# A change to a kernel

A Trainium2 kernel in raw Bass. Each change is traced through the code before it is run; then its result is given, and at the end why.

## The inputs

From the reference program:

~~~python
kernel_name = 'mk_metaformer_d1_conv_nhwc256_r4_1f0901'
~~~

The reference program's inputs, by name, type and shape:

~~~text
x: float32 [1, 128, 32, 64]
L0_conv_protein_pair: float32 [1, 128, 128, 64]
L0_conv_compound_pair: float32 [1, 32, 32, 64]
L0_conv_z_mask: float32 [1, 128, 32, 1]
L0_conv_ln_w: float32 [64]
L0_conv_ln_b: float32 [64]
L0_conv_lnc_w: float32 [32]
L0_conv_lnc_b: float32 [32]
L0_conv_g1_w: float32 [32, 64]
L0_conv_g1_b: float32 [32]
L0_conv_g2_w: float32 [32, 64]
L0_conv_g2_b: float32 [32]
L0_conv_l1_w: float32 [32, 64]
L0_conv_l1_b: float32 [32]
L0_conv_l2_w: float32 [32, 64]
L0_conv_l2_b: float32 [32]
L0_conv_eg_w: float32 [64, 64]
L0_conv_eg_b: float32 [64]
L0_conv_las_w: float32 [64, 32]
L0_conv_las_b: float32 [64]
L0_ffn_W_gat: float32 [64, 16]
L0_ffn_att_src: float32 [4, 4]
L0_ffn_att_dst: float32 [4, 4]
L0_ffn_b_gat: float32 [16]
L0_ffn_ln_gamma: float32 [16]
L0_ffn_ln_beta: float32 [16]
L0_ffn_W1: float32 [4, 64, 128]
L0_ffn_b1: float32 [4, 128]
L0_ffn_W2: float32 [4, 128, 64]
L0_ffn_b2: float32 [4, 64]
L0_ffn_edge_index: int32 [2, 262144]
~~~

## The kernel

This version passes the check below. Parts that the changes do not touch are left out, as marked.

~~~python
from contextlib import ExitStack
import concourse.bass as bass
from concourse import mybir
from concourse.alu_op_type import AluOpType as ALU
F32 = mybir.dt.float32
BF16 = mybir.dt.bfloat16
I32 = mybir.dt.int32
ACT = mybir.ActivationFunctionType
AX = mybir.AxisListType
P = 128
NC = 32
E = 64
C = 32
NODES = P * NC
LAST = NODES - 1
HEADS, EXPERTS = 4, 4
HF = HEADS * EXPERTS
ROW = HF + 2 * HEADS
HIDDEN = 2 * E
EDGES = 262144
EC = EDGES // P
OWNED = NC * NODES
NONE = -1.0e30
FOLDS = (1024, 512, 256, 128)
TAKES = (16, 24, 32, 48)
LIST = FOLDS[-1] + sum(TAKES)
SLOTS = 176
# ... lines 28 to 38 left out
PAIRS = OHC // 2
REP = 32
FIRST_K = 64
PAIRS_F = EXPERTS * 4
PARTS = (0, 112, 152, SLOTS)
SOMETIMES = (160, 168)
OUT_PARTS = (0, 11, 21, NC)
COUNT_FROM = PAIRS_F - OHB
KNOW_MORE_AT = COUNT_FROM
EARLY_W, LATE_W = 3 * E + E + 10 * E + 4 * E + 4 + NC + 4 * E, 7 * HF + EXPERTS * (HIDDEN + E + 2)
# ... lines 49 to 54 stand in the diff
    def up(self):
        self.n += 1
        return 1
def build(nc, x, pp, comp, edges, early, late, out,
          force_general=False):
    ctx = ExitStack()
    def sb(name, shape, dt=F32):
        return ctx.enter_context(nc.sbuf_tensor(name, shape, dt))
    def sem(name):
        return ctx.enter_context(nc.semaphore(name))
    node_rows = nc.dram_tensor("node_rows", (NODES, ROW), F32, kind="Internal").ap()
    slot_rows = nc.dram_tensor("slot_rows", (P * SLOTS, ROW), F32, kind="Internal").ap()
    feat_dram = nc.dram_tensor("feat_dram", (P, FEATS * LIST), BF16, kind="Internal").ap()
    state_rows = nc.dram_tensor("state_rows", (NODES, ROW), F32, kind="Internal").ap()
    stage_a = sb("stage_a", [P, 16384])
    stage_b = sb("stage_b", [P, EXPERTS * NC * E])
    stage_c = sb("stage_c", [P, 6400])
    def carve(region, dt=F32):
        at = [0]
        def take(*shape):
            n = 1
            for d in shape:
                n *= d
            words = n if dt == F32 or dt == I32 else n // 2
            ap = region[:, at[0]:at[0] + words]
            at[0] += words
            assert at[0] <= region.shape[1]
            if dt != F32:
                ap = ap.bitcast(dt)
            if len(shape) == 1:
                return ap
            names = "abcd"[:len(shape)]
            sizes = {c: d for c, d in zip(names, shape)}
            return ap.rearrange(f"p ({' '.join(names)}) -> p {' '.join(names)}", **sizes)
        return take
    a1 = carve(stage_a)
    tiles = a1(TILES, E)
    ppc = a1(C, P)
    squares_a = a1(GT * E)
    seg = carve(stage_a, BF16)(NC, SLOTS)
    onehot = carve(stage_a, BF16)(2, 2, 64, OHC)
    a4 = carve(stage_a, I32)
    gen_dst, gen_src = a4(EC), a4(EC)
    gen_keys, gen_plain = (stage_a[:, n * EC:(n + 1) * EC] for n in (2, 3))
    a5 = carve(stage_a[:, 4 * EC:16384])
    same = a5(P)
    earlier = a5(P)
    others = a5(HEADS, P)
    notsame, first_of = a5(P), a5(P)
    src_row, dst_row, old_row, new_row = a5(ROW), a5(ROW), a5(ROW), a5(ROW)
    payload = a5(HEADS + HF)
    escore, emax, expo = a5(HEADS), a5(HEADS), a5(2, HEADS)
# ... lines 107 to 114 stand in the diff
    b1_ = carve(stage_b)
    sig = b1_(NC, 2 * E)
    ab = b1_(NC, E)
    abT = b1_(8, P)
    nb = b1_(NC, C)
    ab2 = nb.rearrange("p j c -> p (j c)").rearrange("p (c k) -> p c k", k=NC)
    yexp = carve(stage_b)(EXPERTS, NC, E)
    edst, esrc = stage_c[:, 0:EC].bitcast(I32), stage_c[:, EC:2 * EC].bitcast(I32)
    gath = carve(stage_c)(SLOTS, ROW)
    c1b_ = carve(stage_c, BF16)
    feats = c1b_(FEATS, LIST)
    turned_feats = c1b_(P // RPT, LIST)
    c1_ = carve(stage_c[:, FEATS * LIST:SLOTS * ROW])
    coll = c1_(Y2)
    keyi = carve(stage_c[:, FEATS * LIST:], I32)(5, LIST)
    clamped = carve(stage_c[:, SLOTS * ROW:6400])(EC)
    assert FEATS * LIST + 5 * LIST <= SOMETIMES[0] * ROW
    c2_ = carve(stage_c[:, SLOTS * ROW:6400])
    wgt = c2_(HEADS, SLOTS)
    carry = c2_(HEADS, SLOTS)
    c3_ = carve(stage_c[:, SLOTS * ROW:6400])
    agg_in = c3_(NC, ROW)
    fin = c3_(8, NC, HEADS)
    ident = sb("ident", [P, P])
    owner_w = sb("owner_w", [P, RPT, P], BF16)
    row_w = sb("row_w", [P, P], BF16)
    row_block = sb("row_block", [P, RPT])
    coef = sb("coef", [P, 7])
    feat_i = sb("feat_i", [P, 2], I32)
    ones_col = sb("ones_col", [P, P])
    iota_j = sb("iota_j", [P, NC])
    iota_i = sb("iota_i", [P, NC], I32)
# ... lines 147 to 153 stand in the diff
    parts = sb("parts", [3, 2, 4 * E], BF16)
    ones_row = sb("ones_row", [3, P], BF16)
    before = sb("before", [P, EXPERTS, EXPERTS])
    bias1 = sb("bias1", [3, 4 * E])
    beta_mean = sb("beta_mean", [P, EXPERTS])
    early_w, late_w = sb("early_w", [P, EARLY_W]), sb("late_w", [P, LATE_W])
    ew, lw = carve(early_w[:, :]), carve(late_w[:, :])
    wT, lasT = ew(3 * E), ew(E)
    bdz, bdp, bdcp = ew(2, 3 * E), ew(2, E), ew(2, E)
    scaled = early_w[:, 4 * E:4 * E + 10 * E]
    bdlas, affine, mask, bias_in = ew(4, E), ew(4), ew(NC), ew(4 * E)[0:3, :]
# ... lines 165 to 167 left out
    stats = sb("stats", [P, 5 * TILES])
    tsum, tmean, tssq, tstd, trstd = (stats[:, n * TILES:(n + 1) * TILES] for n in range(5))
    xr = sb("xr", [P, 4, XT])
    tT = sb("tT", [P, 2, 4, P])
    psig = sb("psig", [P, 2, 8, C])
    cpw = sb("cpw", [P, 8, C])
    bdc = sb("bdc", [P, 8, 4, NC])
    nstat = sb("nstat", [P, 6, NC])
    xn = sb("xn", [P, NC, E])
    xnT = sb("xnT", [P, NC // 2, P])
    rows = sb("rows", [P, NC, ROW])
    last_row = sb("last_row", [P, ROW])
    number_i, outer_i, middle_i, inner_i = (xnT[:, n, :].bitcast(I32) for n in range(4))
    outer_f, middle_f, inner_f, square_f, square_2, square_3, pf = (xnT[:, n, :] for n in range(4, 11))
    work = xn[:, :, :].rearrange("p j e -> p (j e)")
    ccand = stats[:, 0:W3]
    left = clamped
    hp1, hq1 = work[:, 0:1024], work[:, 1024:2048]
    hp2, hq2, hr, fs = (left[:, 512 * n:512 * (n + 1)] for n in range(4))
    hx, fy = work[:, 0:512], work[:, 512:1024]
    hq3, hx1, fx2 = (work[:, 1024 + 256 * n:1280 + 256 * n] for n in range(3))
    hm, hn = left[:, 0:256], left[:, 256:512]
    hb, hz, fw, fc = (left[:, 512 + 128 * n:640 + 128 * n] for n in range(4))
    CLAMPED_TAKES = ((fc, 40), (fw, 16), (fx2, 24), (fy, 32), (fs, 8))
    cidx = work[:, W3:2 * W3].bitcast(I32)
    cdigit = work[:, 0:W3].bitcast(I32)
    hi16, lo16 = work[:, 2 * W3:5 * W3 // 2].bitcast(BF16), work[:, W3:3 * W3 // 2].bitcast(BF16)
# ... lines 195 to 201 left out
    counts = sb("counts", [P, 5])
# ... lines 203 to 228 left out
    pair_ps = bank[4][:, 0:P]
    per_key_ps = bank[4][:, P:P + 64]
    vec, act_, pe_, pool_ = sem("vec"), sem("act"), sem("pe"), sem("pool")
    x_in, edges_in, comp_in, params_in = (sem(n) for n in ("x_in", "edges_in", "comp_in", "params_in"))
    pp_in = [sem(f"pp_in{n}") for n in range(P // GT)]
    consts = sem("consts")
    bias_made, bias_copied, weights_scaled = sem("bias_made"), sem("bias_copied"), sem("weights_scaled")
    diagonals_zero = sem("diagonals_zero")
    summed, centered, squared, sumsq, normed = sem("summed"), sem("centered"), sem("squared"), sem("sumsq"), sem("normed")
# ... lines 238 to 244 stand in the diff
    x1_ready, xn_centered, xn_squared, xn_sumsq, xn_std, xn_ready, gat_done, rows_ready, rows_stored, last_in = (
        sem(n) for n in ("x1_ready", "xn_centered", "xn_squared", "xn_sumsq", "xn_std", "xn_ready", "gat_done",
                         "rows_ready", "rows_stored", "last_in"))
    keys_ready, keys_counted, feats_ready, feats_stored, feats_in, shown, keys_taken = (
        sem(n) for n in ("keys_ready", "keys_counted", "feats_ready", "feats_stored", "feats_in", "shown",
                         "keys_taken"))
    seg_ready, dslot_done = sem("seg_ready"), sem("dslot_done")
    more_ready, more_summed, more_known, gathered_more, last_gathered = (
        sem(n) for n in ("more_ready", "more_summed", "more_known", "gathered_more", "last_gathered"))
    clamped_parts = sem("clamped_parts")
    numbers, row_weights = sem("numbers"), sem("row_weights")
    missing_ready, missing_summed, flag_ready, idx_ready, tails_ready, head_started = (
        sem(n) for n in ("missing_ready", "missing_summed", "flag_ready", "idx_ready", "tails_ready", "head_started"))
    gathered = [sem(f"gathered{n}") for n in range(len(PARTS) - 1)]
    onehots_ready, hist_used, hist_copied, hist_summed, counting_ready = (
        sem(n) for n in ("onehots_ready", "hist_used", "hist_copied", "hist_summed", "counting_ready"))
    exps_wanted, exps_done, slots_ready, slots_stored, tails_in = (
        sem(n) for n in ("exps_wanted", "exps_done", "slots_ready", "slots_stored", "tails_in"))
# ... lines 263 to 266 left out
    groups = [(0, GT), (GT, GT), (XT, CT)] + [(XT + CT + GT * n, GT) for n in range(P // GT)]
# ... lines 268 to 271 left out
    NX, NCP, NPR, NLAS = NC // 2, 1, P // 8, NC // 8
# ... lines 273 to 283 left out
    def project_bank(n):
        return bank[2 + n % 4 if n < NX else 2 + n % 2]
    EARLY = NX + NCP + 8
# ... lines 287 to 295 left out
    def _(sp):
        sp.dma_start(esrc, edges[0].rearrange("(p c) -> p c", p=P)).then_inc(edges_in, 16)
        sp.dma_start(edst, edges[1].rearrange("(p c) -> p c", p=P)).then_inc(edges_in, 16)
        sp.dma_start(xin[:, :, :], x.rearrange("a i j e -> (a i) j e")).then_inc(x_in, 16)
        sp.dma_start(early_w[:, :], early).then_inc(params_in, 16)
        sp.dma_start(tiles[:, XT:XT + CT, :],
                     comp.rearrange("a j k e -> (a j k) e").rearrange("(t p) e -> p t e", p=P)).then_inc(comp_in, 16)
        for n in range(P // GT):
            sp.dma_start(tiles[:, XT + CT + GT * n:XT + CT + GT * (n + 1), :],
                         pp[0, GT * n:GT * (n + 1), :, :].rearrange("i k e -> k i e")).then_inc(pp_in[n], 16)
# ... lines 306 to 313 left out
        sp.dma_start(last_row[:, :], node_rows[LAST, :].partition_broadcast(P)).then_inc(last_in, 16)
        for n, (a, b) in enumerate(zip(PARTS, PARTS[1:])):
# ... lines 316 to 318 left out
        with sp.If(sp.value_load(flag[0:1, 0:1], min_val=0, max_val=1) > 0):
# ... lines 320 to 324 left out
            sp.wait_ge(gen_written, 16 * EC)
            sp.wait_ge(gen_state, 16)
            sp.dma_start(agg_in.rearrange("p j r -> p (j r)"), state_rows.rearrange("(p j) r -> p (j r)", p=P)) \
                .then_inc(gen_back, 16)
        for n, (a, b) in enumerate(zip(OUT_PARTS, OUT_PARTS[1:])):
            if b < NC:
                sp.wait_ge(out_ready, n + 1)
            else:
                sp.wait_ge(out_last_ready, 1)
            sp.dma_start(out[0, :, a:b, :], xin[:, a:b, :]).then_inc(out_stored, 16)
        sp.wait_ge(out_stored, 16 * (len(OUT_PARTS) - 1))
    @block.gpsimd
# ... lines 337 to 343 stand in the diff
        g.dma_start(late_w[:, :], late).then_inc(late_in, 16)
        g.memset(ident[:, :], 0.0).then_inc(pool_, t.up())
        g.memset(ones_col[:, :], 1.0).then_inc(pool_, t.up())
        g.memset(ones_row[:, :], 1.0).then_inc(pool_, t.up())
        g.memset(eps[:, 0:1], 1e-6).then_inc(pool_, t.up())
        g.memset(eps[:, 1:2], 1e-5).then_inc(pool_, t.up())
        g.iota(iota_i[:, :], [[1, NC]], base=0, channel_multiplier=0).then_inc(pool_, t.up())
        g.iota(own_i[:, :], [[0, 1]], base=0, channel_multiplier=SLOTS).then_inc(pool_, t.up())
        g.memset(row_block[:, :], 1.0).then_inc(pool_, t.up())
        g.memset(before[:, :, :], 0.0).then_inc(pool_, t.up())
        pool.wait_ge(pool_, t.n)
        g.affine_select(out=ident[:, :], in_=ident[:, :], compare_op=ALU.not_equal, fill=1.0, base=0,
                        pattern=[[-1, P]], channel_multiplier=1).then_inc(pool_, t.up())
        g.tensor_copy(iota_j[:, :], iota_i[:, :]).then_inc(pool_, t.up())
        g.tensor_copy(own[:, :], own_i[:, :]).then_inc(pool_, t.up())
        for e in range(1, EXPERTS):
            g.memset(before[:, e, 0:e], 1.0).then_inc(pool_, t.up())
        pool.wait_ge(pool_, t.n)
        for sign, base in ((1, 0), (-1, FEATS - 1)):
            g.affine_select(out=row_block[:, :], in_=row_block[:, :], compare_op=ALU.is_ge, fill=0.0, base=base,
                            pattern=[[-sign * FEATS, RPT]], channel_multiplier=sign).then_inc(pool_, t.up())
            pool.wait_ge(pool_, t.n)
        pool.wait_ge(row_weights, 1)
        g.tensor_tensor(owner_w[:, :, :], row_w[:, :].unsqueeze(1).to_broadcast([P, RPT, P]), wide(row_block[:, :], P),
                        ALU.mult).then_inc(pool_, t.up())
        pool.wait_ge(pool_, t.n)
        g.tensor_tensor(same_pair[:, :].rearrange("p (u v) -> p u v", v=2),
                        ident[:, 0:P:2].unsqueeze(2).to_broadcast([P, 64, 2]),
                        ident[:, 1:P:2].unsqueeze(2).to_broadcast([P, 64, 2]), ALU.add).then_inc(pool_, t.up())
        g.iota(count_i[:, :], [[1, 64]], base=FIRST_K, channel_multiplier=0).then_inc(pool_, t.up())
# ... lines 374 to 384 stand in the diff
            part = tiles[:, a:a + m, :]
            g.tensor_scalar(tmean[:, a:a + m], tsum[:, a:a + m], 1.0 / E, None, ALU.mult).then_inc(pool_, t.up())
            pool.wait_ge(pool_, t.n)
            g.tensor_tensor(part, xin[:, a:a + m, :] if a < XT else part, wide(tmean[:, a:a + m], E), ALU.subtract) \
# ... lines 389 to 405 stand in the diff
                        ALU.mult).then_inc(masked_ab, 1)
        g.tensor_tensor(ab[:, :, 0:C], ab[:, :, 0:C], wide(mask[:, :], C), ALU.mult).then_inc(masked_ab, 1)
        g.tensor_tensor(sig[:, :, E:2 * E], sig[:, :, E:2 * E], wide(mask[:, :], E), ALU.mult).then_inc(masked_ab, 1)
        pool.wait_ge(blocks_done, 2)
        g.tensor_copy(count_k, count_i[:, :].unsqueeze(2).to_broadcast([P, 64, REP])).then_inc(counting_ready, 1)
        g.memset(gath[:, SOMETIMES[0]:SLOTS, :], 0.0).then_inc(pool_, t.up())
        pool.wait_ge(pool_, t.n)
        pool.wait_ge(rows_stored, 16)
        for n, (a, b) in enumerate(zip(PARTS, PARTS[1:])):
# ... lines 415 to 421 left out
        for n, (a, b) in enumerate(zip(SOMETIMES, SOMETIMES[1:] + (SLOTS,))):
# ... lines 423 to 436 left out
        with pool.If(pool.value_load(flag[0:1, 0:1], min_val=0, max_val=1) > 0):
# ... lines 438 to 443 left out
            with pool.Fori(0, EC) as step:
                pool.wait_ge(gen_idx, step + 1)
                pool.sem_inc(gen_tick)
                for n, (row, table, col) in enumerate(((src_row, node_rows, 1), (dst_row, node_rows, 2),
# ... lines 448 to 453 left out
                g.indirect_dma_start(out=state_rows[:, :],
                                     out_offset=bass.IndirectOffsetOnAxis(ap=gi[:, 3:4], axis=0), in_=new_row,
                                     in_offset=None, bounds_check=NODES - 1, oob_is_err=False).then_inc(gen_written, 16)
# ... lines 457 to 461 left out
        for e in range(EXPERTS):
            g.tensor_tensor(yexp[:, e, js, :], yexp[:, e, js, :], wide(fin[:, 3, js, e], E), ALU.mult).then_inc(pool_, t.up())
        for e in range(EXPERTS):
            pool.wait_ge(pool_, t.n - (3 if e == 0 else 0))
            g.tensor_tensor(xin[:, js, :], xin[:, js, :], yexp[:, e, js, :], ALU.add) \
                .then_inc(*((out_last_ready, 1) if e == 3 else (pool_, t.up())))
    @block.scalar
    def _(act):
        a_ = nc.scalar
        t = Tally(act_)
        def square(n):
            a, m = groups[n]
            act.wait_ge(centered, n + 1)
            if n >= 2:
                act.wait_ge(sumsq, n - 1)
            a_.activation(v3(squares[n % 2][:, 0:m * E], E), tiles[:, a:a + m, :], ACT.Square).then_inc(squared, 1)
        def copy_turned(n, dst):
            act.wait_ge(turned, n + 1)
            a_.activation(dst, v3(bank[n % 2][:, :], P), ACT.Copy).then_inc(copied, 1)
        def copy_tile(n):
            if n >= 2:
                act.wait_ge(projected, 4 * (n - 1) if n - 2 < 4 else (NX + NCP if n - 2 == 4 else NX + NCP + n - 6))
            copy_turned(n, tT[:, n % 2])
        def sigmoid(n):
            act.wait_ge(projected, n + 1)
            ps = project_bank(n)
            if n < NX:
                a_.activation(sig[:, x_tiles(n), :], v3(ps[:, 0:6 * E], 3 * E)[:, :, E:3 * E], ACT.Sigmoid) \
                    .then_inc(sigmoided, 1)
            else:
# ... lines 492 to 518 stand in the diff
            else:
                if n in (5, 7):
# ... lines 521 to 529 stand in the diff
            act.wait_ge(bank_read, NX + 1)
            act.wait_ge(diagonals_zero, 1)
            for r in range(4):
                for c4 in range(4):
                    ins = a_.activation(bdc[C * c4:C * (c4 + 1), :, c4, r:NC:4],
                                        cpw[C * r:C * (r + 1), :, c4:C:4].rearrange("k t g -> k g t"), ACT.Copy)
            ins.then_inc(bdc_ready, 1)
        def pair_bank(n):
            sigmoid(n)
            k = n - NX - NCP
            if -1 <= k < NPR - 2:
                copy_tile(k + 7)
        for n in range(NX, EARLY):
            pair_bank(n)
            if n == NX:
                compound_diagonals()
        n = 5 + NPR
        for m in range(SHOWS):
            if m % BANK_EVERY == 0 and EARLY + m // BANK_EVERY < NX + NCP + NPR:
                pair_bank(EARLY + m // BANK_EVERY)
            elif m == AT_TURN_AB:
                for b in range(2):
                    copy_turned(n + b, abT[:, 4 * b:4 * b + 4, :])
            elif m == AT_CENTER + 2:
                act.wait_ge(nb_centered, 2)
                a_.activation(squares[0], nb.rearrange("p j c -> p (j c)"), ACT.Square).then_inc(nb_squared, 1)
            elif m == AT_SUMSQ + 2:
                act.wait_ge(nb_sumsq, 1)
                a_.activation(nstat[:, 2], nstat[:, 1], ACT.Sqrt, bias=eps[:, 1:2], scale=1.0 / C).then_inc(nb_std, 1)
            elif m in (AT_TOKENS + 2, AT_TOKENS + 3):
                act.wait_ge(xn_centered, 1)
                b = m - AT_TOKENS - 2
                a_.activation(v3(squares[b], E), xn[:, 16 * b:16 * b + 16, :], ACT.Square).then_inc(xn_squared, 1)
            elif m == AT_TURN_NB + 1:
                act.wait_ge(projected, NX + NCP + NPR)
# ... lines 565 to 567 left out
        a_.activation(nstat[:, 2], nstat[:, 1], ACT.Sqrt, bias=eps[:, 1:2], scale=1.0 / E).then_inc(xn_std, 1)
# ... lines 569 to 572 left out
        def gelu(k):
# ... lines 574 to 576 left out
            for q in range(2):
                a_.activation(hids[k % 2][:, q].rearrange("p t n -> p (t n)"), bank[q][:, :], ACT.Gelu,
                              bias=b1s[:, k // 4:k // 4 + 1]).then_inc(gelued, 1)
        def copy_yt(k):
# ... lines 581 to 583 left out
            a_.activation(yt[:, k % 2], bank[2][:, :], ACT.Identity, bias=b2s[:, k // 4:k // 4 + 1]).then_inc(yt_copied, 1)
        def copy_y(k):
            e, b = k // 4, k % 4
            act.wait_ge(y_turned, k + 1)
            a_.activation(yexp[:, e, 8 * b:8 * b + 8, :], v3(bank[3][:, :], E), ACT.Copy).then_inc(y_copied, 1)
        def exponentials(n):
            a, b = PARTS[n], PARTS[n + 1]
            act.wait_ge(exps_wanted, n + 1)
            for what in (carry, wgt):
                a_.activation(what[:, :, a:b], what[:, :, a:b], ACT.Exp).then_inc(exps_done, 1)
# ... lines 594 to 605 left out
        with act.If(act.value_load(flag[0:1, 0:1], min_val=0, max_val=1) > 0):
            with act.Fori(0, EC) as step:
                act.wait_ge(gen_exp, step + 1)
                a_.activation(expo, expo, ACT.Exp).then_inc(gen_exped, 1)
        act.wait_ge(fin_wanted, 1)
        a_.activation(fin[:, 0:3], fin[:, 0:3], ACT.Exp).then_inc(fin_done, 1)
        act.wait_ge(fin_wanted, 2)
        a_.activation(nstat[:, 2], nstat[:, 1], ACT.Sqrt, bias=eps[:, 1:2], scale=1.0 / HF).then_inc(fin_done, 1)
        act.wait_ge(fin_wanted, 3)
        a_.activation(fin[:, 3], fin[:, 3], ACT.Exp).then_inc(fin_done, 1)
    @block.tensor
    def _(pe):
# ... lines 618 to 620 left out
        pe.wait_ge(params_in, 16)
        p_.matmul(bank[7][0:3, 0:3 * E], affine[0:E, 1:2].to_broadcast([E, 3]), wT[0:E, :], start=True, stop=True)
        p_.matmul(bank[7][0:3, 3 * E:4 * E], affine[0:C, 3:4].to_broadcast([C, 3]), lasT[0:C, :], start=True, stop=True).then_inc(bias_made, 1)
        def turn(n, sources):
            if n >= 2:
                pe.wait_ge(copied, n - 1)
            for m, src in enumerate(sources):
# ... lines 628 to 667 left out
        pe.wait_ge(weights_scaled, 2)
# ... lines 669 to 677 left out
        project_comp(NX, 0)
        turn_tiles(6)
        def protein(n):
            k = n - NX - NCP
# ... lines 682 to 685 left out
        for n in range(NX + NCP, EARLY):
# ... lines 687 to 697 left out
        def project_last(m):
            if m == 0:
                pe.wait_ge(copied, n + 4)
            k = NX + NCP + NPR + m
# ... lines 702 to 705 left out
            for h in range(2):
                g = 2 * m + h
                mm = p_.matmul(ps[:, 4 * E * h:4 * E * (h + 1)], tT[:, g // 4, g % 4, :],
                               bdlas.rearrange("p a b -> p (a b)"), start=False, stop=True, skip_group_check=True)
            mm.then_inc(projected, 1)
        for m in range(SHOWS):
            if m == 0:
                pe.wait_ge(feats_in, 16)
            if m < 2:
                pe.wait_ge(bank_read, NX - 1 + m)
# ... lines 716 to 722 left out
            if m % BANK_EVERY == 0 and EARLY + m // BANK_EVERY < NX + NCP + NPR:
                protein(EARLY + m // BANK_EVERY)
            elif m == AT_TURN_AB - 1:
# ... lines 726 to 729 left out
            elif AT_BLOCKS <= m < AT_BLOCKS + 8 * BLOCK_EVERY and (m - AT_BLOCKS) % BLOCK_EVERY == 0:
                if m == AT_BLOCKS:
                    pe.wait_ge(bdc_ready, 1)
                    pe.wait_ge(masked_ab, 2)
                    pe.wait_ge(bank_read, NX + NCP + NPR)
                    pe.wait_ge(copied, n + 2)
                blocks((m - AT_BLOCKS) // BLOCK_EVERY)
            elif m == AT_TURN_NB:
# ... lines 738 to 741 left out
            elif m in AT_LAS:
# ... lines 743 to 785 left out
        pe.wait_ge(bank_read, NX + NCP + NPR + NLAS)
# ... lines 787 to 805 left out
        p_.matmul(bank[5][:, 0:1], ones_col[:, :], counts[:, 2:3], start=True, stop=False)
        p_.matmul(bank[5][:, 0:1], ones_col[:, :], counts[:, 4:5], start=False, stop=True).then_inc(missing_summed, 1)
        pe.wait_ge(flag_ready, 1)
        with pe.If(pe.value_load(flag[0:1, 0:1], min_val=0, max_val=1) > 0):
            pe.wait_ge(y_copied, PAIRS_F)
            with pe.Fori(0, EC) as step:
# ... lines 812 to 821 left out
    def _(dve):
        v = nc.vector
        t = Tally(vec)
        def total(n):
            a, m = groups[n]
            if n == 0:
                dve.wait_ge(x_in, 16)
            elif n == 2:
                dve.wait_ge(comp_in, 16)
            elif n > 2:
                dve.wait_ge(pp_in[n - 3], 16)
            src = xin[:, a:a + m, :] if a < XT else tiles[:, a:a + m, :]
            v.tensor_reduce(tsum[:, a:a + m], src, AX.X, ALU.add).then_inc(summed, 1)
        def total_sq(n):
            a, m = groups[n]
            dve.wait_ge(squared, n + 1)
            v.tensor_reduce(tssq[:, a:a + m], v3(squares[n % 2][:, 0:m * E], E), AX.X, ALU.add).then_inc(sumsq, 1)
        def settle():
            dve.wait_ge(vec, t.n)
# ... lines 841 to 850 left out
        for n, (number, op, factor) in enumerate(((0.0, ALU.is_equal, -1.0), (1.0, ALU.is_equal, 2.0), (2.0, ALU.is_equal, 2.0),
                                                  (3.0, ALU.is_equal, 2.0), (4.0, ALU.is_equal, -1.0), (4.5, ALU.is_ge, 1.0))):
# ... lines 853 to 866 left out
        v.scalar_tensor_tensor(pf, square_f, coef[:, 5:6], pf, ALU.mult, ALU.add).then_inc(vec, t.up())
        settle()
        v.tensor_scalar(row_w[:, :], pf, coef[:, 1:2], None, ALU.add).then_inc(row_weights, 1)
        dve.wait_ge(edges_in, 32)
        v.tensor_scalar(plain_src, esrc, float(LAST), None, ALU.is_lt).then_inc(vec, t.up())
        v.scalar_tensor_tensor(ktmp, edst, float(NODES), esrc, ALU.mult, ALU.add).then_inc(vec, t.up())
        dve.wait_ge(vec, t.n - 1)
        v.scalar_tensor_tensor(plain, edst, float(NODES), plain_src, ALU.is_lt, ALU.mult).then_inc(vec, t.up())
        settle()
# ... lines 876 to 881 stand in the diff
            larger = larger_of[n] if width > FOLDS[-1] else cand1[:, 0:width]
            a, b = source[:, 0:width], source[:, width:2 * width]
            v.tensor_tensor(larger, a, b, ALU.max).then_inc(vec, t.up())
            v.tensor_tensor(smaller_of[n], a, b, ALU.min).then_inc(*((keys_folded, 1) if n == 0 else (vec, t.up())))
            settle()
        def sweep_keys(r, replace):
            taken = FOLDS[-1]
            for n, (take, width) in enumerate(zip(TAKES, FOLDS)):
                if r < take // 8:
                    top = cand1[:, taken + 8 * r:taken + 8 * r + 8]
                    if not replace:
                        v.max(top, smaller_of[n]).then_inc(vec, t.up())
                    elif r < take // 8 - 1:
                        v.match_replace(smaller_of[n], top, smaller_of[n], 0.0).then_inc(vec, t.up())
# ... lines 896 to 902 stand in the diff
        v.reciprocal(xr[:, 1], xr[:, 0]).then_inc(vec, t.up())
        settle()
        v.scalar_tensor_tensor(xr[:, 2], tssq[:, 0:XT], 1.0 / E, xr[:, 1], ALU.mult, ALU.mult).then_inc(vec, t.up())
        settle()
        v.tensor_tensor(xr[:, 2], xr[:, 2], xr[:, 1], ALU.mult).then_inc(var2_x, 1)
        total(2)
        dve.wait_ge(std2_x, 1)
# ... lines 910 to 918 stand in the diff
        for k in range(3):
            part = parts[:, k % 2, :]
            v.tensor_copy(part, bias1[:, :]).then_inc(vec, t.up())
            settle()
            if k < 2:
                v.tensor_tensor(bias1[:, :], bias1[:, :], part, ALU.subtract).then_inc(vec, t.up())
            if k == 0:
                v.tensor_scalar(zbias[:, :], part, ident[0:3, 0:1], None, ALU.mult).then_inc(vec, t.up())
            else:
# ... lines 928 to 932 left out
        def make_features():
            outer, middle, inner, top_i = (keyi[:, n] for n in range(1, 5))
            spare = rows[:, :, :].rearrange("p j r -> p (j r)")
            outer_at, middle_at, inner_at = (spare[:, LIST * n:LIST * (n + 1)] for n in range(3))
            spare_i = dslot[:, :, :].rearrange("p h l -> p (h l)")
            mid_i, bottom_i = (spare_i[:, LIST * n:LIST * (n + 1)].bitcast(I32) for n in range(2))
            far = cand2[:, 0:LIST]
            v.memset(feats[:, 4, :], PENALTY).then_inc(vec, t.up())
            settle()
            v.tensor_scalar(keyi[:, 0], cand1[:, :], -1.0, None, ALU.add).then_inc(vec, t.up())
            settle()
            v.tensor_single_scalar(outer, keyi[:, 0], 22, ALU.arith_shift_right).then_inc(vec, t.up())
            for part, by, mask_ in ((middle, 20, 3), (inner, 17, 7)):
                v.tensor_scalar(part, keyi[:, 0], by, mask_, ALU.arith_shift_right, ALU.bitwise_and).then_inc(vec, t.up())
            for part, bits in ((top_i, 0x10000), (mid_i, 0xFF00), (bottom_i, 0xFF)):
                v.tensor_single_scalar(part, keyi[:, 0], bits, ALU.bitwise_and).then_inc(vec, t.up())
            settle()
            for part, digit, centre in ((outer_at, outer, -2.0), (middle_at, middle, -2.0), (inner_at, inner, -4.0)):
                v.tensor_scalar(part, digit, centre, None, ALU.add).then_inc(vec, t.up())
            v.tensor_copy(feats[:, 5], top_i).then_inc(vec, t.up())
            v.tensor_copy(feats[:, 6], mid_i).then_inc(vec, t.up())
            v.tensor_scalar(feats[:, 7], bottom_i, 1.0, None, ALU.add).then_inc(vec, t.up())
            dve.wait_ge(vec, t.n - 3)
            for n, part in enumerate((outer_at, middle_at, inner_at)):
                v.tensor_scalar(feats[:, 1 + n], part, PENALTY, None, ALU.mult).then_inc(vec, t.up())
            v.scalar_tensor_tensor(far, outer_at, PENALTY, outer_at, ALU.mult, ALU.mult).then_inc(vec, t.up())
            for part in (middle_at, inner_at):
                dve.wait_ge(vec, t.n - (1 if part is middle_at else 2))
                v.scalar_tensor_tensor(part, part, PENALTY, part, ALU.mult, ALU.mult).then_inc(vec, t.up())
            settle()
            v.tensor_tensor(far, far, middle_at, ALU.add).then_inc(vec, t.up())
            settle()
            v.tensor_tensor(feats[:, 0], far, inner_at, ALU.add).then_inc(vec, t.up())
            settle()
            v.engine_nop().then_inc(feats_ready, 1)
        def read_bank(n):
            dve.wait_ge(sigmoided, n + 1)
            ps = project_bank(n)
            if n < NX:
                v.tensor_tensor(ab[:, x_tiles(n), :], v3(ps[:, 0:6 * E], 3 * E)[:, :, 0:E], sig[:, x_tiles(n), 0:E],
                                ALU.mult).then_inc(bank_read, 1)
            elif n < NX + NCP:
                v.tensor_tensor(cpw[:, :, :], v3(ps[:, :], E)[:, :, 0:C], psig[:, n % 2], ALU.mult).then_inc(bank_read, 1)
            else:
# ... lines 977 to 1010 stand in the diff
                v.max(dest[:, 8 * r:8 * r + 8], source[:, :]).then_inc(vec, t.up())
                settle()
                if r < SLOTS // 8 - 1:
                    v.match_replace(source[:, :], dest[:, 8 * r:8 * r + 8], source[:, :], 0.0).then_inc(vec, t.up())
                between(r)
                settle()
        def clamped_rest():
            def halves(ap):
                return ap[:, 0:ap.shape[1] // 2], ap[:, ap.shape[1] // 2:]
            def split(larger, smaller, a, b):
                v.tensor_tensor(larger, a, b, ALU.max).then_inc(vec, t.up())
                v.tensor_tensor(smaller, a, b, ALU.min).then_inc(vec, t.up())
            dve.wait_ge(normed, len(groups))
            split(hp1, hq1, *halves(left))
            settle()
            split(hp2, hq2, *halves(hp1))
            split(hr, fs, *halves(hq1))
            settle()
            split(ccand[:, 0:256], hq3, *halves(hp2))
            split(hx, fy, hq2, hr)
            settle()
            split(hx1, fx2, *halves(hx))
            v.memset(ccand[:, KEPT3:W3], 0.0).then_inc(vec, t.up())
            settle()
            split(hm, hn, hq3, hx1)
            settle()
            split(ccand[:, 256:384], hb, *halves(hm))
            split(hz, fw, *halves(hn))
            settle()
            split(ccand[:, 384:512], fc, hb, hz)
            settle()
            for r in range(5):
                taken = 512
                for source, take in CLAMPED_TAKES:
                    if r < take // 8:
                        v.max(ccand[:, taken + 8 * r:taken + 8 * r + 8], source).then_inc(vec, t.up())
# ... lines 1047 to 1049 left out
                for source, take in CLAMPED_TAKES:
                    if r < take // 8 - 1:
                        v.match_replace(source, ccand[:, taken + 8 * r:taken + 8 * r + 8], source, 0.0).then_inc(vec, t.up())
# ... lines 1053 to 1069 left out
        def channel_scale():
            dve.wait_ge(nb_std, 1)
            v.reciprocal(nstat[:, 3], nstat[:, 2]).then_inc(vec, t.up())
# ... lines 1073 to 1075 left out
        def update(m):
            if m == 0:
                dve.wait_ge(masked_ab, 3)
            n = NX + NCP + NPR + m
# ... lines 1080 to 1097 left out
        def token_scale():
            dve.wait_ge(xn_std, 1)
            v.reciprocal(nstat[:, 3], nstat[:, 2]).then_inc(vec, t.up())
# ... lines 1101 to 1113 left out
        for m in range(SHOWS):
# ... lines 1115 to 1119 left out
            if m % BANK_EVERY == 0 and EARLY + m // BANK_EVERY < NX + NCP + NPR:
                read_bank(EARLY + m // BANK_EVERY)
            if m == AT_SUM:
                channel_sums()
            elif m == AT_CENTER:
                channel_center()
            elif m == AT_SUMSQ:
                channel_squares()
            elif m == AT_SCALE:
                channel_scale()
            elif m in AT_UPDATE:
                update(AT_UPDATE.index(m))
            elif m == AT_TOKENS:
                token_center()
            elif m in AT_TOKEN_SQUARES:
# ... lines 1135 to 1153 left out
        def local_index(a, b):
# ... lines 1155 to 1157 left out
            v.tensor_single_scalar(locali[:, 2, a:b], locali[:, 0, a:b], NODES - 1, ALU.bitwise_and).then_inc(idx_ready, 1)
        def between_merges(r):
            if r == INDEX_FIRST // 8:
                local_index(0, INDEX_FIRST)
            elif r == AT_ROWS:
                node_row_parts()
        merge(cand2[:, :], recv, between_merges)
        local_index(INDEX_FIRST, SLOTS)
        v.tensor_single_scalar(locali[:, 1], locali[:, 0], 12, ALU.arith_shift_right).then_inc(vec, t.up())
        v.tensor_scalar(local[:, :], locali[:, 0], 0.0, None, ALU.is_ge).then_inc(vec, t.up())
        settle()
        v.tensor_copy(tgt[:, :], locali[:, 1]).then_inc(vec, t.up())
        v.tensor_copy(tgt_ps, locali[:, 1]).then_inc(vec, t.up())
        v.tensor_reduce(counts[:, 1:2], local[:, :], AX.X, ALU.add).then_inc(vec, t.up())
        settle()
# ... lines 1173 to 1182 stand in the diff
        v.tensor_reduce(per_dst[:, :], seg, AX.X, ALU.add).then_inc(vec, t.up())
        settle()
        v.tensor_scalar(present[:, :], per_dst[:, :], 0.5, None, ALU.is_gt).then_inc(vec, t.up())
        v.tensor_tensor_scan(upto[:, :], ones_col[:, 0:NC], per_dst[:, :], 0.0, ALU.mult, ALU.add).then_inc(vec, t.up())
        settle()
        v.tensor_tensor(upto[:, :], per_dst[:, :], upto[:, :], ALU.subtract).then_inc(vec, t.up())
        settle()
        v.tensor_scalar(tailf[:, :], upto[:, :], counts[:, 1:2], -1.0, ALU.add, ALU.add).then_inc(vec, t.up())
        settle()
        v.tensor_scalar(tailf[:, :], tailf[:, :], 0.0, None, ALU.max).then_inc(vec, t.up())
# ... lines 1193 to 1198 left out
        v.tensor_scalar(reset[:, :], head[:, :], NONE, None, ALU.mult).then_inc(vec, t.up())
        settle()
        v.tensor_scalar(head[:, :], head[:, :], -1.0, 1.0, ALU.mult, ALU.add).then_inc(vec, t.up())
        for j in range(NC):
            for h in range(HEADS):
                a_dst = rows[:, j, HF + HEADS + h:HF + HEADS + h + 1]
                if j == 0:
                    v.tensor_scalar(dslot[:, h], seg[:, j, :], a_dst, None, ALU.mult).then_inc(dslot_done, 1)
                else:
                    dve.wait_ge(dslot_done, HEADS * (j - 1) + h + 1)
# ... lines 1209 to 1215 stand in the diff
            settle()
            v.tensor_scalar(digit, cdigit, float(FIRST_K), None, ALU.add).then_inc(vec, t.up())
            settle()
        for digit, place in zip((hi16, lo16), digit_ps):
            v.tensor_copy(place, digit.bitcast(F32)).then_inc(vec, t.up())
        dve.wait_ge(dslot_done, HEADS * NC)
        settle()
        dve.wait_ge(counting_ready, 1)
        def onehots(b):
            if b >= 2:
                dve.wait_ge(hist_used, b - 1)
            for h, val in enumerate(digit_ps):
# ... lines 1228 to 1284 left out
        v.tensor_scalar(counts[:, 4:5], nstat[:, 0, 0:1], -1.0, None, ALU.mult).then_inc(missing_ready, 1)
# ... lines 1286 to 1318 left out
        with dve.If(dve.value_load(flag[0:1, 0:1], min_val=0, max_val=1) > 0):
# ... lines 1320 to 1325 left out
            v.tensor_scalar(gen_plain, gen_src, float(LAST), None, ALU.min).then_inc(gen_steps, n0.up())
            dve.wait_ge(gen_steps, n0.n)
            v.scalar_tensor_tensor(gen_keys, gen_dst, float(NODES), gen_plain, ALU.mult, ALU.add) \
                .then_inc(gen_steps, n0.up())
            dve.wait_ge(gen_steps, n0.n)
            v.tensor_scalar(gen_plain, gen_dst, float(NODES), None, ALU.is_lt).then_inc(gen_steps, n0.up())
# ... lines 1332 to 1337 left out
            with dve.Fori(0, EC) as step:
# ... lines 1339 to 1346 left out
                v.tensor_single_scalar(gi[:, 1:2], gi[:, 0:1], NODES - 1, ALU.bitwise_and).then_inc(gen_steps, k.up())
                v.tensor_scalar(gi[:, 2:3], gi[:, 0:1], 12, NODES - 1, ALU.arith_shift_right, ALU.bitwise_and) \
# ... lines 1349 to 1383 left out
                v.tensor_scalar(write1, write1, -2.0 * NODES, 2.0 * NODES, ALU.mult, ALU.add).then_inc(gen_steps, k.up())
# ... lines 1385 to 1417 left out
        v.reciprocal(fin[:, 6], fin[:, 5]).then_inc(vec, t.up())
# ... lines 1419 to 1449 left out
        v.reciprocal(nstat[:, 3], nstat[:, 2]).then_inc(vec, t.up())
# ... lines 1451 to 1479 left out
        v.reciprocal(nstat[:, 3], nstat[:, 1]).then_inc(vec, t.up())
# ... lines 1481 to 1494 left out
def laid_out(inputs):
# ... lines 1496 to 1509 left out
    bias = np.zeros((P, 4 * E), np.float32)
    bias[0:3] = np.concatenate([conv[n] for n in ("l1_b", "l2_b", "g1_b", "g2_b", "eg_b", "las_b")])
    early = np.concatenate([
# ... lines 1513 to 1517 left out
        conv["z_mask"].reshape(P, NC), bias], axis=1)
# ... lines 1519 to 1538 left out
~~~

## The check

Each version is built for the chip and then run in the instruction-level simulator with its race detector on. The run must end, and the outputs must be finite and agree with the reference within bounds. A version can fail by a data race, a semaphore race, a deadlock, NaN or inf, wrong values, a read of memory that it has not written, or a refusal by the build. The simulator fills memory that was never written with NaN and refuses most reads of bytes that still belong to an earlier tile.

## Change 1, to the kernel above

~~~diff
--- before.py
+++ after.py
@@ -49,6 +49,7 @@
 XT, CT = NC, NC * NC // P
 TILES = XT + CT + P
 GT = 16
+BATCH = 7
 class Tally:
     def __init__(self, sem):
         self.sem, self.n = sem, 0
@@ -107,8 +108,7 @@
     key1, valid1, dst1, rank1, write1 = (a5(1) for _ in range(5))
     gi = carve(stage_a[:, 16384 - 8:16384], I32)(8)
     yscratch = stage_a[:, TILES * E:TILES * E + EC]
-    ktmp, plain_src, plain, dst_next = (stage_b[:, n * EC:(n + 1) * EC] for n in range(4))
-    dst_ok = ktmp
+    ktmp, plain_src, plain, dst_left = (stage_b[:, n * EC:(n + 1) * EC] for n in range(4))
     f1_ = carve(stage_b[:, EC:3 * EC])
     larger_of = [f1_(n) if n > FOLDS[-1] else None for n in FOLDS]
     smaller_of = [f1_(n) for n in FOLDS]
@@ -147,7 +147,7 @@
     own_i = sb("own_i", [P, 1], I32)
     own = sb("own", [P, 1])
     eps = sb("eps", [P, 2])
-    limits = sb("limits", [P, 3])
+    limits = sb("limits", [P, 1])
     zbias = sb("zbias", [3, 4 * E], BF16)
     pbias = sb("pbias", [3, E], BF16)
     cbias = sb("cbias", [3, E], BF16)
@@ -238,7 +238,7 @@
     std_x, std_rest, rstd, var2_x, std2_x = sem("std_x"), sem("std_rest"), sem("rstd"), sem("var2_x"), sem("std2_x")
     turned, copied, projected, sigmoided, bank_read = sem("turned"), sem("copied"), sem("projected"), \
         sem("sigmoided"), sem("bank_read")
-    limits_set, keys_folded, clamped_ready = (sem(n) for n in ("limits_set", "keys_folded", "clamped_ready"))
+    limits_set, keys_folded = (sem(n) for n in ("limits_set", "keys_folded"))
     masked_ab, bdc_ready, blocks_done, nb_centered, nb_squared, nb_sumsq, nb_std, nb_ready = (
         sem(n) for n in ("masked_ab", "bdc_ready", "blocks_done", "nb_centered", "nb_squared", "nb_sumsq", "nb_std",
                          "nb_ready"))
@@ -337,7 +337,7 @@
     def _(pool):
         g = nc.gpsimd
         t = Tally(pool_)
-        for n, value in enumerate((1.0, 0.5 - LAST, NODES - 0.5)):
+        for n, value in enumerate((float(NODES),)):
             g.memset(limits[:, n:n + 1], value).then_inc(limits_set, 1)
         g.iota(number_i, [[1, P]], base=0, channel_multiplier=0).then_inc(numbers, 1)
         g.iota(feat_i[:, 0:1], [[0, 1]], base=0, channel_multiplier=1).then_inc(numbers, 1)
@@ -374,11 +374,6 @@
         pool.wait_ge(pool_, t.n)
         g.memset(per_dst[:, :], 0.0).then_inc(consts, 1)
         g.memset(bdc[:, :, :, :], 0.0).then_inc(diagonals_zero, 1)
-        def clamped_keys():
-            pool.wait_ge(clamped_parts, 1)
-            g.tensor_tensor(clamped, clamped, dst_ok, ALU.mult).then_inc(pool_, t.up())
-            pool.wait_ge(pool_, t.n)
-            g.tensor_tensor(clamped, clamped, dst_next, ALU.mult).then_inc(clamped_ready, 1)
         def center(n):
             a, m = groups[n]
             pool.wait_ge(summed, n + 1)
@@ -389,17 +384,16 @@
                 .then_inc(centered, 1)
         def divide(n):
             a, m = groups[n]
-            pool.wait_ge(rstd, 1 if a < XT else 2)
+            pool.wait_ge(rstd, 1 if a < XT else (2 if n < BATCH else 3))
             pool.wait_ge(squared, n + 1)
             part = tiles[:, a:a + m, :]
             g.tensor_tensor(part, part, wide(trstd[:, a:a + m], E), ALU.mult).then_inc(normed, 1)
-        for which in (range(2), range(2, len(groups))):
-            for n in which:
+        for centers, divides in ((range(2), range(2)), (range(2, BATCH + 2), range(2, BATCH)),
+                                 (range(BATCH + 2, len(groups)), range(BATCH, len(groups)))):
+            for n in centers:
                 center(n)
-            for n in which:
+            for n in divides:
                 divide(n)
-            if which[0] == 0:
-                clamped_keys()
         pool.wait_ge(bank_read, NX)
         pool.wait_ge(params_in, 16)
         g.tensor_tensor(ab2, ab[:, :, C:E].rearrange("p k c -> p c k"), mask[:, :].unsqueeze(1).to_broadcast([P, C, NC]),
@@ -492,27 +486,27 @@
                 if n >= NX + 2:
                     act.wait_ge(bank_read, n - 1)
                 a_.activation(psig[:, n % 2], v3(ps[:, :], E)[:, :, C:E], ACT.Sigmoid).then_inc(sigmoided, 1)
-        act.wait_ge(limits_set, 3)
+        act.wait_ge(limits_set, 1)
         act.wait_ge(edges_in, 32)
-        a_.activation(dst_next, edst, ACT.Identity, bias=limits[:, 0:1])
-        a_.activation(clamped, esrc, ACT.Sign, bias=limits[:, 1:2]).then_inc(act_, t.up())
-        act.wait_ge(keys_ready, 1)
-        a_.activation(dst_ok, edst, ACT.Sign, bias=limits[:, 2:3], scale=-1.0).then_inc(act_, t.up())
-        act.wait_ge(act_, t.n)
-        a_.activation(clamped, clamped, ACT.Relu)
-        a_.activation(dst_ok, dst_ok, ACT.Relu).then_inc(clamped_parts, 1)
+        a_.activation(dst_left, edst, ACT.Relu, bias=limits[:, 0:1], scale=-1.0).then_inc(clamped_parts, 1)
+        act.wait_ge(clamped_parts, 1)
+        a_.activation(yscratch, dst_left, ACT.Sign, accum_out=counts[:, 0:1]).then_inc(keys_counted, 1)
         square(0)
         square(1)
         act.wait_ge(sumsq, 2)
         a_.activation(xr[:, 0], tssq[:, 0:XT], ACT.Sqrt, bias=eps[:, 0:1], scale=1.0 / E).then_inc(std_x, 1)
         act.wait_ge(var2_x, 1)
         a_.activation(xr[:, 3], xr[:, 2], ACT.Sqrt, bias=eps[:, 1:2]).then_inc(std2_x, 1)
-        a_.activation(yscratch, work, ACT.Sign, accum_out=counts[:, 0:1]).then_inc(keys_counted, 1)
-        act.wait_ge(clamped_ready, 1)
-        act.wait_ge(keys_counted, 1)
-        a_.activation(yscratch, clamped, ACT.Sign, accum_out=counts[:, 3:4]).then_inc(keys_counted, 1)
+        split = XT + CT + GT * (BATCH - 3)
+        batches = ((XT, split, BATCH), (split, TILES, len(groups)))
+        def root_of_rest(n):
+            a, b, after = batches[n]
+            act.wait_ge(sumsq, after)
+            a_.activation(tstd[:, a:b], tssq[:, a:b], ACT.Sqrt, bias=eps[:, 1:2], scale=1.0 / E).then_inc(std_rest, 1)
         for n in range(2, len(groups)):
             square(n)
+            if n == BATCH + 1:
+                root_of_rest(0)
             if n == 2:
                 copy_tile(0)
                 copy_tile(1)
@@ -521,9 +515,7 @@
                     copy_tile((n - 1) // 2)
                 for m in range(2):
                     sigmoid(2 * (n - 3) + m)
-        act.wait_ge(sumsq, len(groups))
-        a_.activation(tstd[:, XT:TILES], tssq[:, XT:TILES], ACT.Sqrt, bias=eps[:, 1:2], scale=1.0 / E) \
-            .then_inc(std_rest, 1)
+        root_of_rest(1)
         copy_tile(4)
         copy_tile(5)
         def compound_diagonals():
@@ -876,6 +868,8 @@
         v.scalar_tensor_tensor(work, ktmp, 1.0, plain, ALU.add, ALU.mult).then_inc(keys_ready, 1)
         total(0)
         total(1)
+        dve.wait_ge(clamped_parts, 1)
+        v.scalar_tensor_tensor(left, esrc, float(LAST), dst_left, ALU.is_ge, ALU.mult).then_inc(vec, t.up())
         dve.wait_ge(keys_ready, 1)
         for n, width in enumerate(FOLDS):
             source = work if n == 0 else larger_of[n - 1]
@@ -896,7 +890,9 @@
                 taken += take
             settle()
         dve.wait_ge(keys_folded, 1)
-        sweep_keys(0, False)
+        dve.wait_ge(params_in, 16)
+        v.tensor_scalar(scaled, scaled, affine[:, 0:1], None, ALU.mult).then_inc(weights_scaled, 1)
+        v.tensor_scalar(bdlas, bdlas, affine[:, 2:3], None, ALU.mult).then_inc(weights_scaled, 1)
         total_sq(0)
         total_sq(1)
         dve.wait_ge(std_x, 1)
@@ -910,9 +906,6 @@
         v.reciprocal(xr[:, 3], xr[:, 3]).then_inc(vec, t.up())
         settle()
         v.tensor_tensor(trstd[:, 0:XT], xr[:, 1], xr[:, 3], ALU.mult).then_inc(rstd, 1)
-        dve.wait_ge(params_in, 16)
-        v.tensor_scalar(scaled, scaled, affine[:, 0:1], None, ALU.mult).then_inc(weights_scaled, 1)
-        v.tensor_scalar(bdlas, bdlas, affine[:, 2:3], None, ALU.mult).then_inc(weights_scaled, 1)
         dve.wait_ge(bias_made, 1)
         v.tensor_tensor(bias1[:, :], bank[7][0:3, 0:4 * E], bias_in[:, :], ALU.add).then_inc(vec, t.up())
         settle()
@@ -977,34 +970,44 @@
                 m = n - NX - NCP
                 v.tensor_tensor(ppc[:, :, 8 * m:8 * m + 8].rearrange("p c i -> p i c"), v3(ps[:, :], E)[:, :, 0:C],
                                 psig[:, n % 2], ALU.mult).then_inc(bank_read, 1)
-        sweep_keys(0, True)
+        split = XT + CT + GT * (BATCH - 3)
+        batches = ((XT, split), (split, TILES))
+        def reciprocal_of_rest(n):
+            a, b = batches[n]
+            dve.wait_ge(std_rest, n + 1)
+            v.reciprocal(trstd[:, a:b], tstd[:, a:b]).then_inc(rstd, 1)
         total(3)
-        sweep_keys(1, False)
-        sweep_keys(1, True)
         total(4)
         total_sq(2)
-        sweep_keys(2, False)
-        sweep_keys(2, True)
         for n in range(5, len(groups)):
             total(n)
             total_sq(n - 2)
+            if n == BATCH + 2:
+                reciprocal_of_rest(0)
             read_bank(2 * n - 10)
             read_bank(2 * n - 9)
-            if n == 5:
-                sweep_keys(3, False)
-                sweep_keys(3, True)
-                sweep_keys(4, False)
-                sweep_keys(4, True)
-                sweep_keys(5, False)
-            elif n == 6:
-                make_features()
         total_sq(len(groups) - 2)
         total_sq(len(groups) - 1)
+        reciprocal_of_rest(1)
         for n in range(NX - 4, NX):
             read_bank(n)
-        dve.wait_ge(std_rest, 1)
-        v.reciprocal(trstd[:, XT:TILES], tstd[:, XT:TILES]).then_inc(rstd, 1)
-        for n in range(NX, EARLY):
+        sweep_keys(0, False)
+        sweep_keys(0, True)
+        sweep_keys(1, False)
+        read_bank(NX)
+        sweep_keys(1, True)
+        sweep_keys(2, False)
+        read_bank(NX + 1)
+        sweep_keys(2, True)
+        sweep_keys(3, False)
+        sweep_keys(3, True)
+        read_bank(NX + 2)
+        sweep_keys(4, False)
+        sweep_keys(4, True)
+        sweep_keys(5, False)
+        read_bank(NX + 3)
+        make_features()
+        for n in range(NX + 4, EARLY):
             read_bank(n)
         def merge(source, dest, between):
             for r in range(SLOTS // 8):
@@ -1173,10 +1176,8 @@
         for n, slots in enumerate(SOMETIMES):
             v.tensor_scalar(more[:, n:n + 1], counts[:, 1:2], float(slots), None, ALU.is_gt) \
                 .then_inc(*((more_ready, 1) if slots == SOMETIMES[-1] else (vec, t.up())))
+        dve.wait_ge(keys_counted, 1)
         v.tensor_tensor(counts[:, 2:3], counts[:, 0:1], counts[:, 1:2], ALU.subtract).then_inc(vec, t.up())
-        dve.wait_ge(keys_counted, 2)
-        settle()
-        v.tensor_tensor(counts[:, 2:3], counts[:, 2:3], counts[:, 3:4], ALU.add).then_inc(vec, t.up())
         every_j = tgt_ps.unsqueeze(1).to_broadcast([P, NC, SLOTS])
         v.tensor_tensor(seg, every_j, wide(iota_j[:, :], SLOTS), ALU.is_equal).then_inc(seg_ready, 1)
         dve.wait_ge(seg_ready, 1)
@@ -1209,7 +1210,7 @@
                     v.scalar_tensor_tensor(dslot[:, h], seg[:, j, :], a_dst, dslot[:, h], ALU.mult, ALU.add) \
                         .then_inc(dslot_done, 1)
         clamped_rest()
-        v.tensor_scalar(cidx, ccand, -1.0, None, ALU.add).then_inc(vec, t.up())
+        v.tensor_scalar(cidx, ccand, -1.0, float(NODES), ALU.mult, ALU.add).then_inc(vec, t.up())
         settle()
         for digit, (op, by) in ((hi16, (ALU.arith_shift_right, 6)), (lo16, (ALU.bitwise_and, 63))):
             v.tensor_single_scalar(cdigit, cidx, by, op).then_inc(vec, t.up())
~~~

### Trace

1. Hunks in order.
 - `BATCH = 7` is added.
 - `dst_next` becomes `dst_left`, and `dst_ok` goes. The slot is `stage_b[:, 3*EC:4*EC]`.
 - `limits` shrinks to one column holding 4096.0. `clamped_ready` and the Pool helper `clamped_keys` go.
 - Pool `center`/`divide` run in three batches, with `rstd` waits of 1, 2 and 3.
 - ACT: one Relu writes `dst_left`, and one Sign writes `yscratch` with `counts[:, 0:1]`. `root_of_rest` is split in two.
 - DVE: a new `left` write; the weight scaling moves earlier; `sweep_keys` and `make_features` move behind the x banks; `reciprocal_of_rest` is split in two.
 - The wait `keys_counted, 2` becomes 1, and the add of `counts[:, 3:4]` goes.
 - `cidx` becomes `4096 - ccand`.

2. Clamped encoding. `dst_left = Relu(4096 - dst)` gives 1..4096 for a valid dst and 0 otherwise. `left = (esrc >= LAST) * dst_left`. A decoded entry is `-ccand + 4096`, which is dst again; an empty entry gives 4096. Could an empty entry be counted as a node? Its high digit is 4096 >> 6 = 64, and adding `FIRST_K` gives 128. `count_i` runs 64..127, so 128 matches nothing, and 128 is exact in bf16. This closes.

3. Count. The Sign sum over `dst_left` counts every edge with dst < 4096. The old sum was plain keys (`esrc < LAST`) plus clamped keys (src >= LAST), which is the same set. `keys_counted` now has one increment, and the wait is for 1. Any other reader of `counts[:, 3:4]` would be in left-out lines; none is printed.

4. ACT start. `act.wait_ge(limits_set, 1)` matches the single memset, and `edges_in, 32` covers `edst`. `dst_left` is signalled by `clamped_parts`; both the ACT Sign and the DVE product wait for it. `left` is 2048 words at `stage_c` 4224..6272, clear of the edges at 0..4096. `yscratch` is `stage_a` 10752..12800, inside `ppc`, which DVE writes only after much later sigmoids on the same strict-FIFO ACT queue. This closes.

5. Does the batching deadlock? There are 11 groups. Pool centers 2..8, then divides 2..6 after `rstd` 2. ACT does `square(8)` (needs `centered` 9 and `sumsq` 7), then `root_of_rest(0)` (needs `sumsq` 7). DVE supplies `total_sq(6)` at n = 8, and at n = 9 does `total(9)`, `total_sq(7)` (`squared` 8, already met) and `reciprocal_of_rest(0)` (`std_rest` 1). Pool then divides and centers 9 and 10. For the second half, `sumsq` 11 follows squares 9 and 10, then `std_rest` 2 and `rstd` 3. No cycle appears in the printed lines.

6. Weight scaling moved up: `params_in` 16 is still waited first. `scaled` is `early_w` 256..896, which touches neither `wT` and `lasT` (0..256) nor `affine`. PE waits for `weights_scaled, 2`. This closes.

7. Moved sweeps: where do their sources live? `f1_ = carve(stage_b[:, EC:3 * EC])` starts at word 2048. The `larger_of` entries take 1024 + 512 + 256, ending at 3840. The `smaller_of` entries are then:
 - [0] 3840..4864
 - [1] 4864..5376
 - [2] 5376..5632
 - [3] 5632..5760
 In the same region, `b1_ = carve(stage_b)` puts `sig` at 0..4096 and `ab` at 4096..6144. So `ab` covers most of `smaller_of`, and the last `sig` pair (3840..4096) covers the rest.

8. Old order. `smaller_of[0]` is swept for r = 0, 1 only (take 16), [1] until r = 2, [2] until r = 3 and [3] until r = 5. Sweeps 0 to 2 ended before `read_bank(0)`. Sweeps 3 to 5 followed only banks 0 and 1, which write `ab` 4096..4352, inside the already finished [0]. The old placement respected the overlap.

9. New order. The loop n = 5..10 calls `read_bank(0)` to `read_bank(11)`, then `read_bank(12)` to `read_bank(15)`. Each does `v.tensor_tensor(ab[:, x_tiles(n), :], ...)`. The body of `x_tiles` is not printed, but the 6E-wide source is two tiles, so bank n takes 4096 + 128n onwards: bank 0 at 4096..4224, bank 6 at 4864..4992, bank 12 at 5632..5760, bank 15 at 6016..6144. Only afterwards does `sweep_keys(0, False)` run `v.max(top, smaller_of[n])`. All four smaller lists have been overwritten by `ab` and `sig` values. The keys set aside by the folds are lost, and `match_replace(smaller_of[n], ...)` writes into `ab`.

10. Is anything ordering those accesses against other engines? Pool does `pool.wait_ge(bank_read, NX)`, which is 16 and is met when `read_bank(15)` completes, before or during the sweeps. Then it reads `ab[:, :, C:E]` and executes `g.tensor_tensor(ab[:, :, 0:C], ab[:, :, 0:C], wide(mask[:, :], C), ALU.mult)`, writing `ab` in place over all 32 tiles. Its other gates include `params_in` 16 and the divides, whose last `rstd` wait is for 3, raised by `reciprocal_of_rest(1)` ahead of `read_bank(12)`. None of them waits for a sweep. The sweeps increment `vec`, which no printed Pool line here waits for, and DVE waits for no `masked_ab` until `update` (`masked_ab, 3`). So DVE's `max` reads and `match_replace` writes at 3840..5760 run beside Pool's reads and writes of the same bytes. The two engines are independent processors: the Trainium skill's architecture overview says only semaphores order them.

11. Same-engine side. `read_bank(12)` writes 5632..5760 and increments `bank_read`; the first sweep's `max` over `smaller_of[3]` reads those bytes with no DVE wait between on that increment. The Trainium skill's Vector engine page says that the pipeline flush does not make a same-engine read-after-write safe, though it measured adjacent instructions and here others intervene. This is a second unordered pair, weaker than step 10.

12. Remaining places. `dst_left` at 6144..8192 shares words with `abT` and `nb`, written long after both its readers. `make_features` now runs after the sweeps; its buffers in `stage_c` held edges whose readers finished early. The late `feats_ready` only delays PE.

13. Weighing. The moved sweeps read storage that `ab` has taken over, which would give wrong selected keys. Before any output is compared, however, the race detector should meet Pool's in-place masking of `ab` against DVE's sweep of the overlapping `smaller_of`, with no semaphore between them on any schedule. The forecast is a data race, with wrong values as the consequence behind it.

Verdict before the run: it fails with a data race (chance of passing: 4 in 100).

### Result

The version failed with a data race.

~~~text
RaceCondition: Single-core race (core 0)
READ(stage_b) without proper synchronization with prior op WRITE(stage_b) which is DVE instruction #95, but this READ is only synchronized with DVE instructions through #93.
Prior Instruction I-2735 : DVE TensorTensor wait:S[sigmoided]>=13 out=[dt.float32@stage_b_set+5632:[[8192, 128], [128, 2], [1, 64]]] in=[dt.float32@bank2_set:[[512, 128], [192, 2], [1, 64]], dt.float32@stage_b_set+3072:[[8192, 128], [256, 2], [1, 64]]] op=AluOpType.mult  update:S[bank_read]++1
Current Instruction I-2745 : DVE Max out=[dt.float32@cand1_set+200:[[248, 128], [1, 8]]] in=[dt.float32@stage_b_set+5632:[[8192, 128], [1, 128]]]  update:S[vec]++1
~~~

## Trying a fix

Step 11 names this pair: I-2735 is `read_bank(12)` writing 5632, I-2745 the `max` over the 128 words of `smaller_of[3]`. A wait would not restore the keys that step 9 shows lost; the smaller lists need bytes outside `ab` and `sig`, such as the spent `edst` words.

~~~diff
--- before.py
+++ after.py
@@ -112,5 +112,6 @@
     f1_ = carve(stage_b[:, EC:3 * EC])
     larger_of = [f1_(n) if n > FOLDS[-1] else None for n in FOLDS]
-    smaller_of = [f1_(n) for n in FOLDS]
+    f2_ = carve(stage_c[:, 0:EC])
+    smaller_of = [f2_(n) for n in FOLDS]
     b1_ = carve(stage_b)
     sig = b1_(NC, 2 * E)
~~~

The lists take 1920 of 2048 `edst` words. DVE settled its own reads and waits for `clamped_parts`, so ACT's Relu has finished; `esrc` and `left` lie higher. `feats` and `turned_feats` reuse words 0 to 1984 only after the settled sweeps. Pool's masking and `ab2` stay in `stage_b`. The risks are a left-out user of low `stage_c` words, or of `rows` and `dslot`, and a hidden fault in the later `make_features`. Chance of passing: 77 in 100.

The patched version passed the check.

The run confirms that `smaller_of` can live in the first 1920 of the 2048 `edst` words and that the check finds no other fault; the patched version was not run on a chip. The patch cures the fault: the sweeps read kept keys again. It adds no wait and gives up neither the late sweeps nor the batches. The risk over left-out users of those words did not show in this run.

## Why change 1 failed

The deciding rule, from the message and the Trainium skill's Vector engine page, is that same-engine order alone does not protect a read after a write. Behind it stands a storage rule: carves that share words need lifetimes that do not overlap.

In the original kernel, sweeps 0 to 2 preceded `read_bank(0)`. Sweeps 3 to 5 followed only banks 0 and 1, whose tiles (likely the first four of `ab`; the body of `x_tiles` is not printed) lie inside the finished `smaller_of[0]`.

A chip is harmed: even in perfect order the code selects from `ab` products and `match_replace` writes into `ab`. That outcome was not run.

The trace in hindsight. Steps 7 to 9 decided it with the overlap of the carves. Step 11 found the very pair reported.

Step 13 is false in "the race detector should meet Pool's in-place masking of `ab` against DVE's sweep": the report is DVE against DVE, the pair step 11 called "weaker than step 10".

Step 10's Pool pair is real by the printed waits but was not run to a report. The patched version lacks it, since `smaller_of` leaves `stage_b`.

Step 9 takes the two tiles of a bank as adjacent, which is false. The printed pattern `[128, 2], [1, 64]` sets two runs of 64 words whose starts are 128 apart, so "bank 12 at 5632..5760" in step 9 and "writes 5632..5760" in step 11 have the right start and the wrong extent: the bank writes 5632..5696 and 5760..5824. With the same pattern, the extents that step 9 gives for banks 0, 6 and 15 are wrong too, and bank 15 cannot start at 6016: its second run would begin at 6144, where `ab` ends. The overlap with `smaller_of[3]` stands.

To carry over. When reads of a carved buffer are moved later, recompute which other carve of the same region is written in between, and check for a wait even when writer and reader share the Vector queue.
